# Earlier token-list readback and matmul in the expert phase, with the Vector engine's share and result-row work spread over later tiles

A Trainium2 kernel in raw Bass, reviewed for correctness before it was run.

## The reference

~~~python
import numpy as np
import jax
import jax.numpy as jnp
def _softmax(x, axis=-1):
    return jax.nn.softmax(x, axis=axis)
def _gelu(x):
    return jax.nn.gelu(x, approximate=True)
def _silu(x):
    return jax.nn.silu(x)
def _sigmoid(x):
    return jax.nn.sigmoid(x)
def _layernorm(x, axis=-1, eps=1e-05):
    m = jnp.mean(x, axis=axis, keepdims=True)
    v = jnp.var(x, axis=axis, keepdims=True)
    return (x - m) / jnp.sqrt(v + eps)
def _scatter_add(tgt, idx, src, axis=0):
    return tgt.at[idx].add(src)
def _segment_sum(src, seg, n):
    return jax.ops.segment_sum(src, seg, n)
kernel_name = 'mk_sandwich_d1_jaxref_r8_bd52fb'
def setup_inputs(seed: int=0):
    np.random.seed(seed)
    _w = jnp.asarray
    def _L0_attn_setup():
        import jax, jax.numpy as jnp
        import numpy as np
        B, S, E, H = (2, 256, 256, 16)
        NOPE, ROPE, VD = (128, 64, 128)
        QH = NOPE + ROPE
        LORA = 64
        ROPE_THETA = 10000.0
        EPS = 1e-06
        def _rope(xp, cos, sin):
            d2 = xp.shape[-1] // 2
            x1, x2 = (xp[..., :d2], xp[..., d2:])
            return jnp.concatenate([x1 * cos - x2 * sin, x2 * cos + x1 * sin], axis=-1)
        key = jax.random.key(seed)
        ks = jax.random.split(key, 5)
        sd = lambda n: 1.0 / np.sqrt(n)
        return {'x': jax.random.normal(ks[0], (B, S, E), jnp.float32), 'wq': jax.random.normal(ks[1], (E, H * QH), jnp.float32) * sd(E), 'wkv_a': jax.random.normal(ks[2], (E, LORA + ROPE), jnp.float32) * sd(E), 'wkv_b': jax.random.normal(ks[3], (LORA, H * (NOPE + VD)), jnp.float32) * sd(LORA), 'wo': jax.random.normal(ks[4], (H * VD, E), jnp.float32) * sd(H * VD), 'kv_norm_scale': jnp.ones((LORA,), jnp.float32)}
    _L0_attn_in = _L0_attn_setup()
    def _L0_ffn_setup():
        import jax, jax.numpy as jnp
        import numpy as np
        B, S, H = (1, 128, 256)
        F = 128
        E = 16
        K = 2
        NS = 1
        ROUTE_SCALE = 1.0
        key = jax.random.key(seed)
        ks = jax.random.split(key, 8)
        def w(k, shape, fan_in):
            return jax.random.normal(k, shape, jnp.float32) * fan_in ** (-0.5)
        return {'hidden_states': jax.random.normal(ks[0], (B, S, H), jnp.float32), 'gate_w': w(ks[1], (H, E), H), 'expert_bias': jnp.zeros((E,), jnp.float32), 'shared_gate_w': w(ks[2], (H, F * NS), H), 'shared_up_w': w(ks[3], (H, F * NS), H), 'shared_down_w': w(ks[4], (F * NS, H), F * NS), 'experts_gate_up': w(ks[5], (E, H, 2 * F), H), 'experts_down': w(ks[6], (E, F, H), F)}
    _L0_ffn_in = _L0_ffn_setup()
    _d = {'L0_attn_x': _L0_attn_in['x'], 'L0_attn_wq': _L0_attn_in['wq'], 'L0_attn_wkv_a': _L0_attn_in['wkv_a'], 'L0_attn_wkv_b': _L0_attn_in['wkv_b'], 'L0_attn_wo': _L0_attn_in['wo'], 'L0_attn_kv_norm_scale': _L0_attn_in['kv_norm_scale'], 'L0_ffn_gate_w': _L0_ffn_in['gate_w'], 'L0_ffn_expert_bias': _L0_ffn_in['expert_bias'], 'L0_ffn_shared_gate_w': _L0_ffn_in['shared_gate_w'], 'L0_ffn_shared_up_w': _L0_ffn_in['shared_up_w'], 'L0_ffn_shared_down_w': _L0_ffn_in['shared_down_w'], 'L0_ffn_experts_gate_up': _L0_ffn_in['experts_gate_up'], 'L0_ffn_experts_down': _L0_ffn_in['experts_down']}
    _x0 = _d['L0_attn_x']
    _d['L0_attn_x'] = jax.random.normal(jax.random.fold_in(jax.random.key(seed), 1), (1, 2048, 256), dtype=_x0.dtype)
    del _x0
    return _d
def reference(L0_attn_x, L0_attn_wq, L0_attn_wkv_a, L0_attn_wkv_b, L0_attn_wo, L0_attn_kv_norm_scale, L0_ffn_gate_w, L0_ffn_expert_bias, L0_ffn_shared_gate_w, L0_ffn_shared_up_w, L0_ffn_shared_down_w, L0_ffn_experts_gate_up, L0_ffn_experts_down):
    def _L0_attn_ref(x, wq, wkv_a, wkv_b, wo, kv_norm_scale):
        import jax, jax.numpy as jnp
        import numpy as np
        B, S, E, H = (2, 256, 256, 16)
        NOPE, ROPE, VD = (128, 64, 128)
        QH = NOPE + ROPE
        LORA = 64
        ROPE_THETA = 10000.0
        EPS = 1e-06
        def _rope(xp, cos, sin):
            d2 = xp.shape[-1] // 2
            x1, x2 = (xp[..., :d2], xp[..., d2:])
            return jnp.concatenate([x1 * cos - x2 * sin, x2 * cos + x1 * sin], axis=-1)
        b, s, _ = x.shape
        q = (x @ wq).reshape(b, s, H, QH).transpose(0, 2, 1, 3)
        q_nope, q_pe = (q[..., :NOPE], q[..., NOPE:])
        kva = x @ wkv_a
        ckv, k_pe = (kva[..., :LORA], kva[..., LORA:])
        ckv = ckv * jax.lax.rsqrt(jnp.mean(ckv * ckv, axis=-1, keepdims=True) + EPS)
        ckv = ckv * kv_norm_scale
        kv = (ckv @ wkv_b).reshape(b, s, H, NOPE + VD).transpose(0, 2, 1, 3)
        k_nope, v = (kv[..., :NOPE], kv[..., NOPE:])
        pos = jnp.arange(s, dtype=jnp.float32)
        inv = 1.0 / ROPE_THETA ** (jnp.arange(0, ROPE, 2, dtype=jnp.float32) / ROPE)
        ang = pos[:, None] * inv
        cos, sin = (jnp.cos(ang), jnp.sin(ang))
        q_pe = _rope(q_pe, cos, sin)
        k_pe = _rope(k_pe[:, None, :, :], cos, sin)
        qs = jnp.concatenate([q_nope, q_pe], axis=-1)
        ks_ = jnp.concatenate([k_nope, jnp.broadcast_to(k_pe, (b, H, s, ROPE))], axis=-1)
        scale = QH ** (-0.5)
        scores = jnp.einsum('bhqd,bhkd->bhqk', qs, ks_) * scale
        causal = jnp.tril(jnp.ones((s, s), dtype=bool))
        scores = jnp.where(causal, scores, jnp.finfo(scores.dtype).min)
        attn = jax.nn.softmax(scores, axis=-1)
        out = jnp.einsum('bhqk,bhkd->bhqd', attn, v)
        out = out.transpose(0, 2, 1, 3).reshape(b, s, H * VD)
        return out @ wo
    def _L0_ffn_ref(hidden_states, gate_w, expert_bias, shared_gate_w, shared_up_w, shared_down_w, experts_gate_up, experts_down):
        import jax, jax.numpy as jnp
        import numpy as np
        B, S, H = (1, 128, 256)
        F = 128
        E = 16
        K = 2
        NS = 1
        ROUTE_SCALE = 1.0
        b, s, h = hidden_states.shape
        x = hidden_states.reshape(-1, h)
        T = x.shape[0]
        router_logits = (x @ gate_w).astype(jnp.float32)
        scores = jax.nn.sigmoid(router_logits)
        _, selected = jax.lax.top_k(scores + expert_bias[None, :], K)
        top_scores = jnp.take_along_axis(scores, selected, axis=1)
        top_scores = top_scores / (top_scores.sum(-1, keepdims=True) + 1e-20)
        top_scores = top_scores * ROUTE_SCALE
        shared = jax.nn.silu(x @ shared_gate_w) * (x @ shared_up_w) @ shared_down_w
        comb = jnp.zeros((T, E), jnp.float32).at[jnp.arange(T)[:, None], selected].add(top_scores)
        routed = jnp.zeros_like(x)
        for e in range(E):
            gu = x @ experts_gate_up[e]
            g, u = jnp.split(gu, 2, axis=-1)
            routed = routed + comb[:, e:e + 1] * (jax.nn.silu(g) * u @ experts_down[e])
        return (shared + routed).reshape(b, s, h)
    x = L0_attn_x
    x = x + _layernorm(_L0_attn_ref(_layernorm(x, axis=-1), L0_attn_wq, L0_attn_wkv_a, L0_attn_wkv_b, L0_attn_wo, L0_attn_kv_norm_scale), axis=-1)
    x = x + _layernorm(_L0_ffn_ref(_layernorm(x, axis=-1), L0_ffn_gate_w, L0_ffn_expert_bias, L0_ffn_shared_gate_w, L0_ffn_shared_up_w, L0_ffn_shared_down_w, L0_ffn_experts_gate_up, L0_ffn_experts_down), axis=-1)
    return x
_drawn_inputs = setup_inputs
def setup_inputs(seed=0):
    import zlib
    import numpy as np
    out = dict(_drawn_inputs(seed))
    spreads = {'L0_attn_kv_norm_scale': (1.0, 0.2), 'L0_ffn_expert_bias': (0.0, 0.1)}
    factors = {}
    for name, (base, spread) in spreads.items():
        noise = np.random.default_rng([zlib.crc32(name.encode()), seed]).standard_normal(out[name].shape)
        drawn = base * np.exp(spread * noise) if base else spread * noise
        out[name] = jnp.asarray(drawn.astype(out[name].dtype))
    for name, factor in factors.items():
        out[name] = (out[name] * factor).astype(out[name].dtype)
    return out
~~~

## The kernel before

This version passed the check below.

Parts that the change does not touch are left out, as marked.

~~~python
from contextlib import ExitStack
import concourse.bass as bass
from concourse import mybir
F32 = mybir.dt.float32
F16 = mybir.dt.float16
BF16 = mybir.dt.bfloat16
U32 = mybir.dt.uint32
ALU = mybir.AluOpType
ACT = mybir.ActivationFunctionType
AX = mybir.AxisListType
P = 128
S, E = 2048, 256
NT = S // P
KE = E // P
H, NOPE, ROPE, VD, LORA = 16, 128, 64, 128, 64
QH = NOPE + ROPE
DK = LORA + ROPE
NP = H // 2
CQ = 512
NC = S // CQ
TC = CQ // P
HG = 4
QG = TC * H // HG
NE, F = 16, 128
NX = NE + 1
TOPK = 2
SHIFT_FROM = 2
MT = (TOPK * S + NE * (P - 1)) // P + 1
GT = NT + MT
XR = 4
SM_SCALE = float(QH) ** -0.5
LN_EPS, RMS_EPS = 1e-5, 1e-6
WS = 64.0
RAW = KE * 2 * F + E
LAG = 2
ST_RING, MX_RING, P_RING = 4, 2, 8
KT_AFTER, PE_AFTER = 7, 12
NEG = -1e30
OUT_PARTS = [(g, j, j + TC // 2) for g in range(NC) for j in (0, TC // 2)]
C_ID, C_COS, C_SIN = 0, P, P + NT * ROPE // 2
C_SEL = C_SIN + NT * ROPE
C_BLK = C_SEL + TC * P
C_IOTA = C_BLK
C_TOK = C_IOTA + NE
C_ROW = C_TOK + NT
C_TILE = C_ROW + 2
C_END = C_TILE + MT
def attention_moe(nc, x, wq, wkv_a, wkv_b, wo, kv_scale, gate_w, bias, sh_gate, sh_up, sh_down,
                  ex_gu, ex_down, c32_d, c16_d, out):
    with ExitStack() as ctx:
        def sb(name, shape, dt=F32):
            return ctx.enter_context(nc.sbuf_tensor(name, shape, dt))
        def sem(name):
            return ctx.enter_context(nc.semaphore(name))
# ... lines 55 to 62 left out
        WO = sb("WO", [P, NP, E])
# ... lines 64 to 93 left out
        res_i = sb("res_i", [P, NT, TOPK], U32)
        tok_i = sb("tok_i", [P, MT], U32)
        expert_i = sb("expert_i", [P, GT], U32)
        A = sb("A", [P, 8192])
        B = sb("B", [P, 4096])
        C = sb("C", [P, 4096])
        D = sb("D", [P, 4096])
# ... lines 101 to 117 left out
        scr = C[:, 1024:4096]
        mapf = D[:, 0:2 * P].rearrange("p (k c) -> p k c", k=2)
        sel_t = D[:, 512:512 + 2 * MT].rearrange("p (k m) -> p k m", k=2)
        xr, ysb, lnt, x1 = (B[:, i * TC * E:(i + 1) * TC * E].rearrange("p (t e) -> p t e", t=TC) for i in range(4))
        xn2h, xn2l = (D[:, i * CQ:(i + 1) * CQ].bitcast(F16).rearrange("p (k t) -> p k t", k=KE) for i in range(2))
# ... lines 123 to 126 left out
        OT = C[:, :]
# ... lines 128 to 146 left out
        xn2_d = nc.dram_tensor("xn2_rows", (S, E), F32, kind="Internal").ap()
        x1_d = nc.dram_tensor("x1_rows", (S, E), F32, kind="Internal").ap()
        res_d = nc.dram_tensor("results", (GT * P, E), F32, kind="Internal").ap()
        map_d = nc.dram_tensor("token_map", (NE * S, 1), F32, kind="Internal").ap()
        ps = ctx.enter_context(nc.psum_tensor("ps", [P, 8, 512], F32))
        BK_O, BK_M = 6, 7
# ... lines 153 to 179 left out
        map_zero, map_in, map_back, rows_out = map(sem, ("map_zero", "map_in", "map_back", "rows_out"))
        sel_ready, tok_ready, tok_done, res_ready = map(sem, ("sel_ready", "tok_ready", "tok_done", "res_ready"))
        row_in = [sem(f"row_in_{r}") for r in range(XR)]
        xg_in = [sem(f"xg_in_{r}") for r in range(XR)]
        res_out = [sem(f"res_out_{r}") for r in range(XR)]
        ex_ready, exh_done, exl_done, gu_ready, silu_done, h_ready, ht_ready, hh_done, hl_done, dn_done, yo_ready = map(
            sem, ("ex_ready", "exh_done", "exl_done", "gu_ready", "silu_done", "h_ready", "ht_ready", "hh_done",
                  "hl_done", "dn_done", "yo_ready"))
        own_in = [sem(f"own_in_{g}") for g in range(NC)]
        got_in = [sem(f"got_in_{k}") for k in range(len(OUT_PARTS))]
        shift_ready, normed, out_ready, out_done = map(sem, ("shift_ready", "normed", "out_ready", "out_done"))
        CR_EXP, CR_PV, CR_SUM, CR_MX, CR_L, CR_O, CR = ST_RING, P_RING, P_RING, MX_RING, 2, 1, 2
# ... lines 192 to 199 left out
        HR = ROPE // 2
        def pe_of(g):
            return qs[:, g, :].rearrange("p (h c) -> p h c", c=DK)[:, :, LORA:]
        def first_unit(qc):
            return sum(NP * units(q) for q in range(qc))
        x_tiles = x.rearrange("b (t p) e -> p (b t) e", p=P)
        out_tiles = out.rearrange("b (t p) e -> p (b t) e", p=P)
        xn2_tiles = xn2_d.rearrange("(t p) e -> p t e", p=P)
        x1_tiles = x1_d.rearrange("(t p) e -> p t e", p=P)
        res_tiles = res_d.rearrange("(t p) e -> p t e", p=P)
        gu_d = ex_gu.rearrange("e (k p) f -> e p k f", p=P)
        def parts_of(g, w):
            if g < 2:
                mem, k = A, 4 * g + w
            else:
                mem, k = ((WQh, WQl), (xnTh, xnTl))[g - 2][w // 2][:, :, :].rearrange("p k c -> p (k c)").bitcast(F32), w % 2
            return mem[:, k * TC * E:(k + 1) * TC * E].rearrange("p (t e) -> p t e", t=TC)
        block = ctx.enter_context(nc.Block())
        @block.sync
        def _(sp):
            for g in range(NC):
                tiles = slice(g * TC, (g + 1) * TC)
                sp.dma_start(xs[:, tiles, :], x_tiles[:, tiles, :]).then_inc(in_x[g], 16)
            sp.dma_start(wq_raw, wq.rearrange("(k p) (h c) -> p k h c", p=P, c=QH)).then_inc(in_wq, 16)
            sp.dma_start(wo_raw, wo.rearrange("(h p) e -> p h e", p=P)).then_inc(in_wo, 16)
            sp.wait_ge(in_const, 32)
            sp.dma_start(map_d.rearrange("(p b c) o -> p b (c o)", p=P, c=P // 2),
                         zerob.bitcast(F32).unsqueeze(1).broadcast_to([P, NE * S // P // (P // 2), P // 2])
                         ).then_inc(map_zero, 16)
            def load_expert(e, r):
                sp.wait_ge(raw_lo, e + 2)
                slot = 1 - r
                sp.dma_start(stage[:, slot, 0:KE * 2 * F].rearrange("p (k f) -> p k f", k=KE),
                             gu_d[e]).then_inc(raw_gu_in[slot], 16)
                sp.dma_start(stage[:, slot, KE * 2 * F:], ex_down[e]).then_inc(raw_dn_in[slot], 16)
            for qc in range(NC):
                tiles = slice(qc * TC, (qc + 1) * TC)
                if qc == NC - 1:
                    sp.wait_ge(q_ready, NC * QG)
                    for k in range(KE):
                        c = k * 2 * F
                        sp.dma_start(stage[:, 0, c:c + F], sh_gate[k * P:(k + 1) * P, :]).then_inc(shared_in, 16)
                        sp.dma_start(stage[:, 0, c + F:c + 2 * F], sh_up[k * P:(k + 1) * P, :]).then_inc(shared_in, 16)
                    sp.dma_start(stage[:, 0, KE * 2 * F:], sh_down).then_inc(shared_in, 16)
                    with sp.Fori(0, NE // 2) as i:
                        for r in range(2):
                            load_expert(2 * i + r, r)
                sp.wait_ge(pv_done, CR_PV + first_unit(qc + 1))
                sp.wait_ge(sum_done, CR_SUM + first_unit(qc + 1))
                sp.dma_start(xr, x_tiles[:, tiles, :]).then_inc(xr_in, 16)
                sp.wait_ge(xn2_ready, (qc + 1) * TC)
                sp.dma_start(xn2_tiles[:, tiles, :], lnt).then_inc(rows_out, 16)
                sp.dma_start(x1_tiles[:, tiles, :], x1).then_inc(rows_out, 16)
            def load_own(n):
                if n >= XR:
                    sp.wait_ge(ex_ready, n - XR + 1)
                sp.dma_start(xg[:, n % XR, :], xn2_tiles[:, n, :]).then_inc(row_in[n % XR], 16)
            def store(n, r):
                sp.wait_ge(yo_ready, CR + n + 1)
                sp.dma_start(res_tiles[:, n, :], yo[:, r, :]).then_inc(res_out[r], 16)
            sp.wait_ge(rows_out, 32 * NC)
            for n in range(XR):
                load_own(n)
            for n in range(XR, NT):
                load_own(n)
                if n - XR - 3 >= 0:
                    store(n - XR - 3, (n - XR - 3) % XR)
                if n == NT - 2:
                    sp.wait_ge(map_in, 16 * NT * TOPK)
                    sp.dma_start(mapf, map_d.rearrange("(k r c) o -> r k (c o)", k=2, c=P)).then_inc(map_back, 16)
            for n in range(NT - XR - 3, NT - XR):
                store(n, n % XR)
            for n in range(NT - XR, NT):
                store(n, n % XR)
            turns = MT // XR // NC
            for g in range(NC):
                tiles = slice(g * TC, (g + 1) * TC)
                a0 = NT // XR + turns * g
                for r in range(XR):
                    store(XR * a0 + r, r)
                if g == 0:
                    for r in range(XR):
                        sp.wait_ge(res_out[r], 16 + 16 * (NT // XR))
                sp.dma_start(parts_of(g, 0), res_tiles[:, tiles, :]).then_inc(own_in[g], 16)
                with sp.Fori(a0 + 1, a0 + turns) as a:
                    for r in range(XR):
                        store(XR * a + r, r)
                sp.dma_start(parts_of(g, 1), x1_tiles[:, tiles, :]).then_inc(own_in[g], 16)
            for g in range(NC):
                sp.wait_ge(out_ready, 2 * (g + 1))
                sp.dma_start(out_tiles[:, g * TC:(g + 1) * TC, :], parts_of(g, 0)).then_inc(out_done, 16)
            sp.wait_ge(out_done, 16 * NC)
        @block.gpsimd
        def _(pool):
            def add_up(qc, p, half):
                KT = TC * (qc + 1)
                n0 = first_unit(qc) + p * units(qc)
                pool.wait_ge(l_done, qc * NP + p + 1)
                for kt in range(1, KT):
                    c0 = max(kt - TC * qc, 0) * P
                    for s in range(2):
                        n, i = n0 + 2 * kt + s, 2 * kt + s
                        pool.wait_ge(exp_done, CR_EXP + n + 1)
                        acc = Pacc[:, half, s, :]
                        if kt == 1:
                            ins = nc.gpsimd.tensor_tensor(acc[:, c0:], Pr[:, s, c0:], Pr[:, i, c0:], ALU.add)
                            if c0:
                                ins = nc.gpsimd.tensor_copy(acc[:, 0:c0], Pr[:, s, 0:c0])
                            ins.then_inc(sum_done, 1 + 2 * s)
                        else:
                            pool.wait_ge(sum_done, CR_SUM + n - 1)
                            nc.gpsimd.tensor_tensor(acc[:, c0:], acc[:, c0:], Pr[:, i % P_RING, c0:],
                                                    ALU.add).then_inc(sum_done, 1)
            def rotate(qc, tile, g):
                n = qc * QG + tile * 4 + g
                pool.wait_ge(q_done, CR + n + 1)
                for dst, src in ((slice(0, HR), slice(HR, ROPE)), (slice(HR, ROPE), slice(0, HR))):
                    sine = sinT[:, qc * TC + tile, dst].unsqueeze(1).broadcast_to([P, 4, HR])
                    ins = nc.gpsimd.tensor_tensor(ropB[:, g % 2, :, dst], pe_of(g)[:, :, src], sine, ALU.mult)
                ins.then_inc(sin_done, 1)
                pool.wait_ge(sin_done, n + 1)
                pool.wait_ge(cos_done, n + 1)
                nc.gpsimd.tensor_tensor(pe_of(g), ropA[:, g % 2], ropB[:, g % 2], ALU.add).then_inc(rope_done, 1)
            def gather(dst, rows, index, done):
                nc.gpsimd.indirect_dma_start(
                    out=dst, out_offset=None, in_=rows,
                    in_offset=bass.IndirectOffsetOnAxis(ap=index, axis=0)).then_inc(done, 16)
            pool.wait_ge(in_const, 32)
            def scatter(qc, t, k):
                if t == qc * TC and k == 0:
                    if qc == 0:
                        pool.wait_ge(map_zero, 16)
# ... lines 332 to 335 left out
            for qc in range(NC):
# ... lines 337 to 339 left out
                if qc:
                    for k in range(TOPK):
                        for j in range(TC):
                            scatter(qc - 1, (qc - 1) * TC + j, k)
                with pool.Fori(0, NP // 2) as i:
                    add_up(qc, 2 * i, 0)
                    add_up(qc, 2 * i + 1, 1)
            for k in range(TOPK):
                for j in range(TC):
                    scatter(NC - 1, (NC - 1) * TC + j, k)
            pool.wait_ge(tok_ready, 1)
            for n in range(NT, GT):
                pool.wait_ge(ex_ready, n - XR + 1)
                gather(xg[:, n % XR, :], xn2_d, tok_i[:, n - NT:n - NT + 1], xg_in[n % XR])
            pool.wait_ge(res_ready, 1)
            for r in range(XR):
                pool.wait_ge(res_out[r], 16 + 16 * (GT // XR))
            for (g, first, n), got in zip(OUT_PARTS, got_in):
                for j in range(first, n):
# ... lines 359 to 361 left out
        def _(act):
# ... lines 363 to 407 left out
            def scores_to_probs(qc, p):
                KT = TC * (qc + 1)
# ... lines 410 to 441 left out
            for qc in range(NC):
# ... lines 443 to 467 left out
                if qc == NC - 1:
                    act.wait_ge(shared_in, 80)
                    copy(WEh[:, NE, :], stage[:, 0, :], WS).then_inc(raw_hi, 1)
                with act.Fori(0, NP) as p:
                    scores_to_probs(qc, p)
                def turned(j):
# ... lines 474 to 493 left out
            def silu(n, r):
                act.wait_ge(gu_ready, CR + n + 1)
                act.wait_ge(h_ready, n + 1)
                nc.scalar.activation(sg[:, r], ps[:, 2 + r, 0:F], ACT.Silu, scale=1 / WS).then_inc(silu_done, 1)
            def h_high(n, r):
                act.wait_ge(ht_ready, CR + n + 1)
                act.wait_ge(dn_done, n + 1)
                copy(hh[:, r], ps[:, 4 + r, 0:P]).then_inc(hh_done, 1)
            def result(n, r, turn):
                act.wait_ge(dn_done, CR + n + 1)
                act.wait_ge(res_out[r], 16 * (turn + 1))
                copy(yo[:, r, :], ps[:, 6 + r % 2, 0:E], 1 / WS).then_inc(yo_ready, 1)
            def step(n, r, a, k=None):
                if k is None or k < GT:
                    x_high(n, r % 2)
                if k is None or 0 <= k - 1 < GT:
                    silu(n - 1, (r - 1) % 2)
                if k is None or 0 <= k - 2 < GT:
                    h_high(n - 2, r % 2)
                if k is None or 0 <= k - 3 < GT:
                    result(n - 3, (r - 3) % XR, a - (r < 3))
            act.wait_ge(rows_out, 32 * NC)
            for k in range(XR):
                step(k, k, 0, k)
            with act.Fori(1, GT // XR) as a:
                for r in range(XR):
                    step(XR * a + r, r, a)
            for k in range(GT, GT + 3):
                step(k, k % XR, GT // XR, k)
            def last_norm(k, g, first, n):
                tiles = slice(g * TC + first, g * TC + n)
# ... lines 525 to 534 left out
        def _(dve):
# ... lines 536 to 540 left out
            V = nc.vector
# ... lines 542 to 548 left out
            for i, two_slots in enumerate((q_done, ql_done, exl_done, gu_ready, h_ready, ht_ready, hl_done, dn_done,
                                           yo_ready)):
                V.memset(mxp[:, 1, i // NC, i % NC:i % NC + 1], 0.0).then_inc(two_slots, CR)
            for r in range(XR):
                V.memset(mxp[:, 0, 2, r:r + 1], 0.0).then_inc(res_out[r], 16)
# ... lines 554 to 633 left out
            def cosines(qc, tile, g):
                n = qc * QG + tile * 4 + g
                dve.wait_ge(q_done, CR + n + 1)
                if not isinstance(n, int) or n >= 2:
                    dve.wait_ge(rope_done, n - 1)
# ... lines 639 to 656 left out
            def maxima(qc, p, j):
                U = units(qc)
# ... lines 659 to 679 left out
            def pair(qc, p, ahead=True, sums=None):
                KT, U = TC * (qc + 1), units(qc)
# ... lines 682 to 796 left out
            for qc in range(NC):
# ... lines 798 to 824 left out
                pair(qc, 0)
                with dve.Fori(1, NP - 1) as p:
                    pair(qc, p, sums=p - 1)
                pair(qc, NP - 1, ahead=False, sums=NP - 2)
# ... lines 829 to 844 left out
            end = ends[(NE.bit_length() - 1) % 2]
            which, col = scr[:, 1536:1536 + MT], scr[:, 1600:1600 + MT]
            def list_ends():
                link(V.tensor_scalar(scr_s[:, :], iota, float(P), None, ALU.mult))
                more = scr[:, 0:NE * NT].rearrange("p (e j) -> p e j", e=NE)
                link(V.tensor_tensor(more, counts[:, 0, :].unsqueeze(2).broadcast_to([P, NE, NT]),
                                     scr_s[:, :].unsqueeze(1).broadcast_to([P, NE, NT]), ALU.is_gt))
                link(V.tensor_reduce(n_tiles, more, AX.X, ALU.add))
                link(V.tensor_copy(ends[0], n_tiles))
                a, d = 0, 1
                while d < NE:
                    V.tensor_copy(ends[1 - a][:, 0:d], ends[a][:, 0:d])
                    link(V.tensor_tensor(ends[1 - a][:, d:], ends[a][:, d:], ends[a][:, 0:NE - d], ALU.add))
                    a, d = 1 - a, 2 * d
            def list_of_tile():
                done = scr[:, 512:512 + MT * NE].rearrange("p (m e) -> p m e", e=NE)
                link(V.tensor_tensor(done, end.unsqueeze(1).broadcast_to([P, MT, NE]),
                                     tile_id.unsqueeze(2).broadcast_to([P, MT, NE]), ALU.is_le))
                link(V.tensor_reduce(which, done, AX.X, ALU.add))
                link(V.tensor_tensor(done, done, n_tiles.unsqueeze(1).broadcast_to([P, MT, NE]), ALU.mult))
                link(V.tensor_reduce(col, done, AX.X, ALU.add))
            def list_columns():
                link(V.tensor_tensor(col, tile_id, col, ALU.subtract))
                link(V.scalar_tensor_tensor(out=col, in0=which, scalar=float(NT), in1=col, op0=ALU.mult, op1=ALU.add))
                link(V.tensor_scalar(col, col, float(NE * NT - 1), None, ALU.min))
                V.tensor_scalar(expert_i[:, NT:], which, float(NE - 1), None, ALU.min)
                for k in range(2):
                    ins = V.tensor_scalar(sel_t[:, k, :], col, row_id[:, k:k + 1], None, ALU.is_equal)
                ins.then_inc(sel_ready, 1)
            def result_rows():
                V.tensor_tensor(scr[:, 320:336], end, n_tiles, ALU.subtract)
                link(V.tensor_scalar(scr[:, 336:352], iota, -float(S), float(NT * P), ALU.mult, ALU.add))
                link(V.scalar_tensor_tensor(out=scr[:, 352:368], in0=scr[:, 320:336], scalar=float(P),
                                            in1=scr[:, 336:352], op0=ALU.mult, op1=ALU.add))
                shift = scr[:, 1792:1792 + TOPK * NT * NE].rearrange("p (k t e) -> p k t e", k=TOPK, t=NT)
                for k in range(TOPK):
                    ins = V.tensor_tensor(shift[:, k], pick[:, k], scr[:, 352:368].unsqueeze(1).broadcast_to([P, NT, NE]),
                                          ALU.mult)
                link(ins)
                moved = scr[:, 1700:1700 + NT * TOPK].rearrange("p (t k) -> p t k", k=TOPK)
                for k in range(TOPK):
                    ins = V.tensor_reduce(moved[:, :, k], shift[:, k], AX.X, ALU.add)
                link(ins)
                V.tensor_tensor(res_i[:, :, :], moved, where[:, :, :], ALU.add).then_inc(res_ready, 1)
            def x_low(n, r):
                dve.wait_ge(exh_done, n + 1)
                V.tensor_tensor(xgl[:, r], ps[:, r, 0:E].rearrange("p (k c) -> p k c", k=KE), xgh[:, r],
                                ALU.subtract).then_inc(exl_done, 1)
            def product(n, r):
                dve.wait_ge(silu_done, n + 1)
                dve.wait_ge(ht_ready, n + 1)
                V.scalar_tensor_tensor(out=hx[:, r], in0=ps[:, 2 + r, F:2 * F], scalar=1 / WS, in1=sg[:, r],
                                       op0=ALU.mult, op1=ALU.mult).then_inc(h_ready, 1)
            def h_low(n, r):
                dve.wait_ge(hh_done, n + 1)
                V.tensor_tensor(hl[:, r], ps[:, 4 + r, 0:P], hh[:, r], ALU.subtract).then_inc(hl_done, 1)
            def step(n, r, k=None):
                if k is None or k < GT:
                    x_low(n, r % 2)
                if k is None or 0 <= k - 1 < GT:
                    product(n - 1, (r - 1) % 2)
                if k is None or 0 <= k - 2 < GT:
                    h_low(n - 2, r % 2)
            for k in range(XR):
                step(k, k, k)
                if k > 0:
                    (list_ends, list_of_tile, list_columns)[k - 1]()
            with dve.Fori(1, NT // XR) as a:
                for r in range(XR):
                    step(XR * a + r, r)
            shares(NC - 1)
            result_rows()
            dve.wait_ge(tok_done, 1)
            V.tensor_copy(tok_i[:, :], ps[:, 7, 256:256 + MT]).then_inc(tok_ready, 1)
            with dve.Fori(NT // XR, GT // XR) as a:
                for r in range(XR):
                    step(XR * a + r, r)
            for k in range(GT, GT + 2):
                step(k, k % XR, k)
            def weighted(g, first, n):
                acc = parts_of(g, 0)
                for k in range(TOPK):
                    for j in range(first, n):
                        ins = V.scalar_tensor_tensor(out=acc[:, j], in0=parts_of(g, 2 + k)[:, j],
                                                     scalar=share[:, g * TC + j, k:k + 1], in1=acc[:, j],
                                                     op0=ALU.mult, op1=ALU.add)
                    link(ins)
                t0, t1 = g * TC + first, g * TC + n
                for t in range(t0, t1):
                    ins = V.bn_stats(st6[:, t, :], acc[:, t - g * TC])
                link(ins)
                for t in range(t0, t1):
                    ins = V.bn_aggr(mv[:, t, :], st6[:, t, :])
                link(ins)
                inv_std(t1, LN_EPS, src=mv[:, t0:t1, 1], first=t0)
                V.scalar_tensor_tensor(out=shiftb[:, t0:t1], in0=mv[:, t0:t1, 0], scalar=-1.0, in1=rstd[:, t0:t1],
                                       op0=ALU.mult, op1=ALU.mult).then_inc(shift_ready, 1)
            def residual(k, g, first, n):
                dve.wait_ge(normed, k + 1)
                acc = parts_of(g, 0)
                V.tensor_tensor(acc[:, first:n], acc[:, first:n], parts_of(g, 1)[:, first:n],
                                ALU.add).then_inc(out_ready, 1)
            for k, (g, first, n) in enumerate(OUT_PARTS):
                if first == 0:
                    dve.wait_ge(own_in[g], 32)
                dve.wait_ge(got_in[k], 16 * (n - first) * TOPK)
                weighted(g, first, n)
                if k:
                    residual(k - 1, *OUT_PARTS[k - 1])
            residual(len(OUT_PARTS) - 1, *OUT_PARTS[-1])
        @block.tensor
        def _(pe):
            T = nc.tensor
            def three(dst, ah, al, bh, bl, first=True, last=True):
                T.matmul(dst, ah, bh, start=first, stop=False)
                T.matmul(dst, ah, bl, start=False, stop=False)
                return T.matmul(dst, al, bh, start=False, stop=last)
            pe.wait_ge(in_const, 32)
            pe.wait_ge(small_lo, 1)
            for t in range(NT + 1):
                if t < NT:
                    pe.wait_ge(xn_ready, t + 1)
                    if t >= 2:
                        pe.wait_ge(xl_done, t - 1)
                    for k in range(KE):
                        ins = T.transpose(ps[:, t % 2, k * P:(k + 1) * P], xn[:, t % 2, k * P:(k + 1) * P], ident)
                    ins.then_inc(xt_ready, 1)
                if t > 0:
                    u = t - 1
                    pe.wait_ge(xl_done, u + 1)
                    if u >= 2:
                        pe.wait_ge(kva_done, u - 1)
                    for k in range(KE):
                        tok = slice(u * P, (u + 1) * P)
                        ins = three(ps[:, 2 + u % 2, 0:DK], xnTh[:, k, tok], xnTl[:, k, tok],
                                    wsmh[:, k, 0:DK], wsml[:, k, 0:DK], k == 0, k == KE - 1)
                    ins.then_inc(kva_ready, 1)
            pe.wait_ge(in_wq, 16)
            pe.wait_ge(in_wkvb, 16)
# ... lines 984 to 1031 left out
            for qc in range(NC):
# ... lines 1033 to 1063 left out
                KT, U = TC * (qc + 1), units(qc)
# ... lines 1065 to 1113 left out
                def pair(p, ahead):
# ... lines 1115 to 1135 left out
                    for kt in range(KT - LAG, KT):
                        values(p, kt)
                pe.wait_ge(ql_done, CR + (qc + 1) * QG)
                if qc:
                    pe.wait_ge(where_ready, qc)
# ... lines 1141 to 1145 left out
                if qc >= SHIFT_FROM:
                    for h in range(2):
                        spread(0, h)
                with pe.Fori(0, NP - 1) as p:
                    pair(p, True)
                pair(NP - 1, False)
# ... lines 1152 to 1174 left out
                        ins.then_inc(t2_ready, 1)
                turn_out(0)
                turn_on(0)
                turn_out(1)
                for j in range(TC):
                    if j + 1 < TC:
                        turn_on(j + 1)
                    if j + 2 < TC:
                        turn_out(j + 2)
                    pe.wait_ge(ont_ready, (qc * TC + j + 1) * 2)
                    if j >= 2:
                        pe.wait_ge(ysb_ready, qc * TC + j - 1)
                    for n in range(NP):
                        ins = T.matmul(ps[:, 4 + j % 2, 0:E], OnT[:, j % 2, n, :], WO[:, n, :],
                                       start=(n == 0), stop=(n == NP - 1))
                    ins.then_inc(mo_ready, 1)
            turn_xn2(NC - 1)
            logits(NC - 1)
            ranks(NC - 1)
            def turn_x(n, r, a, gathered):
                if gathered:
                    pe.wait_ge(xg_in[r], 16 * (a + 1 - NT // XR))
                else:
                    pe.wait_ge(row_in[r], 16 * (a + 1))
                pe.wait_ge(exl_done, n + 1)
                for k in range(KE):
                    ins = T.transpose(ps[:, r % 2, k * P:(k + 1) * P], xg[:, r, k * P:(k + 1) * P], ident)
                ins.then_inc(ex_ready, 1)
            def experts_of(a, tiles=2 * XR):
                return nc.values_load_multi_w_load_instructions(
                    expert_i[0:1, bass.ds((a - 1) * XR, tiles)], engines=[mybir.EngineType.PE],
                    min_val=0, max_val=NE,
                    skip_runtime_bounds_check_because="they are made as the least of a count and NE - 1")[1]
            def gate_up(n, r, e):
                pe.wait_ge(exl_done, CR + n + 1)
                pe.wait_ge(h_ready, n + 1)
                for k in range(KE):
                    w = slice(k * 2 * F, (k + 1) * 2 * F)
                    ins = three(ps[:, 2 + r, 0:2 * F], xgh[:, r, k], xgl[:, r, k], WEh[:, e, w], WEl[:, e, w],
                                k == 0, k == KE - 1)
                ins.then_inc(gu_ready, 1)
            def turn_h(n, r):
                pe.wait_ge(h_ready, CR + n + 1)
                pe.wait_ge(hl_done, n + 1)
                T.transpose(ps[:, 4 + r, 0:P], hx[:, r], ident).then_inc(ht_ready, 1)
            def down(n, r, e):
                pe.wait_ge(hl_done, CR + n + 1)
                pe.wait_ge(yo_ready, n + 1)
                w = slice(KE * 2 * F, KE * 2 * F + E)
                three(ps[:, 6 + r, 0:E], hh[:, r], hl[:, r], WEh[:, e, w], WEl[:, e, w]).then_inc(dn_done, 1)
            def step(n, r, a, experts, k=None, gathered=False):
                if k is None or k < GT:
                    turn_x(n, r, a, gathered)
                if k is None or 0 <= k - 1 < GT:
                    gate_up(n - 1, (r - 1) % 2, experts[XR + r - 1])
                if k is None or 0 <= k - 2 < GT:
                    turn_h(n - 2, r % 2)
                if k is None or 0 <= k - 3 < GT:
                    down(n - 3, (r - 3) % 2, experts[XR + r - 3])
            pe.wait_ge(raw_lo, 2 + NX)
            pe.wait_ge(where_ready, NC)
            shared = [NE] * 2 * XR
            for k in range(XR):
                step(k, k, 0, shared, k)
            with pe.Fori(1, NT // XR) as a:
                for r in range(XR):
                    step(XR * a + r, r, a, shared)
            pe.wait_ge(sel_ready, 1)
            pe.wait_ge(map_back, 16)
            pe.wait_ge(yo_ready, CR + NT - 3)
            for k in range(2):
                ins = T.matmul(ps[:, 7, 256:256 + MT], mapf[:, k, :], sel_t[:, k, :], start=(k == 0), stop=(k == 1))
            ins.then_inc(tok_done, 1)
            pe.wait_ge(tok_ready, 1)
            with pe.Fori(NT // XR, GT // XR) as a:
                experts = experts_of(a)
                for r in range(XR):
                    step(XR * a + r, r, a, experts, gathered=True)
            experts = experts_of(GT // XR, XR)
            for k in range(GT, GT + 3):
                step(k, k % XR, GT // XR, experts, k)
def constants():
    import numpy as np
    c = np.zeros((P, C_END), np.float32)
    c[:, C_ID:C_ID + P] = np.eye(P)
    pos = np.arange(S, dtype=np.float32)
    inv = np.float32(1.0) / np.float32(10000.0) ** (np.arange(0, ROPE, 2, dtype=np.float32) / np.float32(ROPE))
    ang = pos[:, None] * inv.astype(np.float32)
    cos, sin = np.cos(ang).astype(np.float32), np.sin(ang).astype(np.float32)
    c[:, C_COS:C_SIN] = cos.reshape(NT, P, ROPE // 2).transpose(1, 0, 2).reshape(P, -1)
    c[:, C_SIN:C_SEL] = np.concatenate([-sin, sin], 1).reshape(NT, P, ROPE).transpose(1, 0, 2).reshape(P, -1)
    sel = np.zeros((P, TC, P), np.float32)
    for b in range(TC):
        for a in range(4):
            sel[32 * a + np.arange(32), b, 32 * b + np.arange(32)] = 1
    c[:, C_SEL:C_BLK] = sel.reshape(P, -1)
    blk = np.zeros((P, TC, P), np.float32)
    for j in range(TC):
        blk[j, j] = -1
    c[:, C_IOTA:C_TOK] = np.arange(NE)
    c[:, C_TOK:C_ROW] = np.arange(P)[:, None] + P * np.arange(NT)
    c[:, C_ROW:C_TILE] = np.arange(P)[:, None] + P * np.arange(2)
    c[:, C_TILE:C_END] = np.arange(MT)
    row, col = np.arange(P)[:, None], np.arange(P)[None]
    ones4 = np.broadcast_to(row < TC, (P, P))
    b16 = np.concatenate([row == col, (col > row) * NEG, (col < row) * NEG, ones4, np.zeros((P, P)), row < col,
                          np.ones((P, P)), blk.reshape(P, -1)], 1)
    return c, (b16.astype(np.float32).view(np.uint32) >> 16).astype(np.uint16)
_INS = ['L0_attn_x', 'L0_attn_wq', 'L0_attn_wkv_a', 'L0_attn_wkv_b', 'L0_attn_wo', 'L0_attn_kv_norm_scale',
        'L0_ffn_gate_w', 'L0_ffn_expert_bias', 'L0_ffn_shared_gate_w', 'L0_ffn_shared_up_w',
        'L0_ffn_shared_down_w', 'L0_ffn_experts_gate_up', 'L0_ffn_experts_down']
def kernel(**inputs):
    import numpy as _np
    import concourse.bacc as _bacc
    from concourse import mybir as _mybir
    from concourse.bass_utils import run_bass_kernel_spmd as _run
    nc = _bacc.Bacc("TRN2", target_bir_lowering=False, num_devices=1)
    arrays, args = {}, []
    given = {name: _np.ascontiguousarray(inputs[name]) for name in _INS}
    given["table_f32"], given["table_bf16"] = constants()
    for name, a in given.items():
        arrays[f"in_{name}"] = a
        args.append(nc.dram_tensor(f"in_{name}", a.shape, _mybir.dt.from_np(a.dtype), kind="ExternalInput").ap())
    args.append(nc.dram_tensor("out_0", (1, S, E), F32, kind="ExternalOutput").ap())
    attention_moe(nc, *args)
    r = _run(nc, [arrays], core_ids=[0])
    return r.results[0]["out_0"]
~~~

## The change

The change takes the token-index work off the critical path between the 16 shared-expert tiles and the 48 routed tiles. The map is read back at tile 10, and the selection matmul runs after tile 11 into spare columns of PSUM bank 0. `tok_i` is therefore ready while tiles 12 to 15 still run, so GpSimd can start its gathers early. `shares(NC - 1)` and `result_rows()` move in between routed tiles, so the Vector engine no longer holds the pipeline at the boundary.

~~~diff
--- before.py
+++ after.py
@@ -263,9 +263,9 @@
             for n in range(XR, NT):
                 load_own(n)
                 if n - XR - 3 >= 0:
                     store(n - XR - 3, (n - XR - 3) % XR)
-                if n == NT - 2:
+                if n == NT - XR - 2:
                     sp.wait_ge(map_in, 16 * NT * TOPK)
                     sp.dma_start(mapf, map_d.rearrange("(k r c) o -> r k (c o)", k=2, c=P)).then_inc(map_back, 16)
             for n in range(NT - XR - 3, NT - XR):
                 store(n, n % XR)
@@ -908,16 +908,22 @@
             for k in range(XR):
                 step(k, k, k)
                 if k > 0:
                     (list_ends, list_of_tile, list_columns)[k - 1]()
-            with dve.Fori(1, NT // XR) as a:
+            with dve.Fori(1, NT // XR - 1) as a:
+                for r in range(XR):
+                    step(XR * a + r, r)
+            dve.wait_ge(tok_done, 1)
+            V.tensor_copy(tok_i[:, :], ps[:, 0, E:E + MT]).then_inc(tok_ready, 1)
+            with dve.Fori(NT // XR - 1, NT // XR + 3) as a:
                 for r in range(XR):
                     step(XR * a + r, r)
             shares(NC - 1)
+            with dve.Fori(NT // XR + 3, NT // XR + 7) as a:
+                for r in range(XR):
+                    step(XR * a + r, r)
             result_rows()
-            dve.wait_ge(tok_done, 1)
-            V.tensor_copy(tok_i[:, :], ps[:, 7, 256:256 + MT]).then_inc(tok_ready, 1)
-            with dve.Fori(NT // XR, GT // XR) as a:
+            with dve.Fori(NT // XR + 7, GT // XR) as a:
                 for r in range(XR):
                     step(XR * a + r, r)
             for k in range(GT, GT + 2):
                 step(k, k % XR, k)
@@ -1235,18 +1241,18 @@
             pe.wait_ge(where_ready, NC)
             shared = [NE] * 2 * XR
             for k in range(XR):
                 step(k, k, 0, shared, k)
-            with pe.Fori(1, NT // XR) as a:
+            with pe.Fori(1, NT // XR - 1) as a:
                 for r in range(XR):
                     step(XR * a + r, r, a, shared)
             pe.wait_ge(sel_ready, 1)
             pe.wait_ge(map_back, 16)
-            pe.wait_ge(yo_ready, CR + NT - 3)
             for k in range(2):
-                ins = T.matmul(ps[:, 7, 256:256 + MT], mapf[:, k, :], sel_t[:, k, :], start=(k == 0), stop=(k == 1))
+                ins = T.matmul(ps[:, 0, E:E + MT], mapf[:, k, :], sel_t[:, k, :], start=(k == 0), stop=(k == 1))
             ins.then_inc(tok_done, 1)
-            pe.wait_ge(tok_ready, 1)
+            for r in range(XR):
+                step(NT - XR + r, r, NT // XR - 1, shared)
             with pe.Fori(NT // XR, GT // XR) as a:
                 experts = experts_of(a)
                 for r in range(XR):
                     step(XR * a + r, r, a, experts, gathered=True)
~~~

## The check

The check is the build for the chip, then a run in the instruction-level simulator with its race detector on. The run must end, and the outputs must be finite and agree with the reference within bounds. The ways it can end:

A. it passes
B. a data race: two accesses to the same memory (SBUF, PSUM or DRAM) that nothing orders, a PSUM bank conflict among them
C. a semaphore race: a wait that different increments can meet, or an increment or clear that is not ordered with a wait and can change what the wait sees
D. deadlock or hang: instructions wait on each other for ever, whether the build finds the cycle, the simulator stops, or the run times out
E. NaN or inf turns up in an output or on the way
F. wrong values: finite, but they differ from the reference by more than the check allows
G. a read of memory that was never written or still holds another tile's data, or an access out of bounds
H. the build refuses the kernel: no space, an operand or instruction that the hardware rules do not allow, or a check of the builder such as low-precision accumulation
I. the chip stops the program with an error

## The review, before the run

Sizes: NT = 16, MT = 48, GT = 64, XR = 4, CR = 2. After x_low(m), `exl_done` stands at m + 3.

**Trip counts.** Vector runs tiles 0–3, 4–11, 12–27, 28–43 and 44–63, then two drain steps. PE runs 0–3, 4–11, an unrolled 12–15 with a = 3, then 16–63 and the drain. Both cover 64 tiles, and `row_in[r]` is asked for 16·4 at a = 3, which is right.

**Deadlock.** SP now waits for `map_in` at n = 10, after load_own(10) and store(3). The scatters run on GpSimd ahead of its `tok_ready` wait, and nothing visible makes them depend on expert tiles. `sel_ready` comes from Vector's step 3. Vector's step 11 needs turn_x(11), gate_up(10) and turn_h(9), all before the token matmul on PE. Result(7), needed by down(9), depends on store(3), which is before the map wait. No cycle found.

**mapf and sel_t in D.** The load is ordered by all 32 scatters through `map_in`, as before. Safe.

**tok_i, xg and expert_i.** Gather 16 waits for `tok_ready` and for `ex_ready` ≥ 13, so slot 0 has been read by turn_x(12). `expert_i` is covered by `sel_ready`. `result_rows` still precedes GpSimd's late need for `res_ready`. Safe.

**Late shares and result_rows.** They now run after tiles 27 and 43, while SP loads parts into A once store(19) has been issued. If `pick` or the score buffers lived in A this would race. `pick` must survive every attention chunk, so separate buffers are likely, but the declarations are not shown.

**Bank 0 before the token matmul.** The last bank 0 tile is 10. gate_up(10) waits for `exl_done` ≥ 13, so x_low(10) is done, and x_high(10) before it. The matmul enters an idle bank, and dropping the `yo_ready` wait is right because bank 7 is no longer used.

**Bank 0 after the token matmul.** This place deserves the least trust. The Vector engine reads `ps[:, 0, E:E + MT]` after `tok_done`. PE goes straight on to step 12, whose turn_x writes `ps[:, r % 2, ...]` with r = 0, again bank 0, columns 0–255.

- turn_x(12) has two waits. One is `row_in[0]` ≥ 64, a load whose own wait is `ex_ready` ≥ 9.
- The other is `pe.wait_ge(exl_done, n + 1)` = 13, which x_low(10) meets. gate_up(10) has already waited for that value.
- The copy stands on Vector after x_low(11), product(10) and h_low(9), so neither wait covers it.
- The old code had `pe.wait_ge(tok_ready, 1)` at this point. It is gone, and only GpSimd waits on `tok_ready` now.

The PE transposes into bank 0 and the Vector copy out of bank 0 are thus unordered, on the same 128 partitions. ACT's x_high(12) can also read bank 0 beside the copy, since it follows turn_x(12) and not the copy.

turn_x(14) would be safe. It needs `exl_done` ≥ 15, x_low(12), which follows the copy on Vector. The two-deep handshake therefore protects every later use of bank 0 but not the first.

The columns do not overlap, so the values alone might survive. The Trainium skill's "PSUM — Partial Sum Buffer" page says that a TensorE write and a VectorE access in one bank and quadrant collide even at disjoint columns, and must be ordered by bank. The old waits around bank 7 guarded just such disjoint columns.

**Numerics and written-bits.** The two-matmul group closes before the transposes begin. A later start clears bits, not data. Indices and dtypes are unchanged.

The repair is to put the wait for `tok_ready` back before turn_x(12), or to use a bank that the next steps leave alone.

Chances: A 13%, B 79%, C 2%, D 2%, E 0.5%, F 1.5%, G 1%, H 0.5%, I 0.5%.

Forecast: B.

## The result

The version failed with a data race.

~~~text
PsumBankConflict: PSUM bank conflict (core 0): DVE READ(ps) and the earlier PE WRITE(ps) both use PSUM bank 0, partitions 0-31, and nothing orders them: the earlier instruction is PE instruction #5787 and engine DVE is only synchronized with PE instructions through #5785. Two engines may not access one 2048-byte PSUM bank within the same 32-partition quadrant at the same time, reads included and whether or not their bytes overlap (here partitions 0-127 on PE and 0-127 on DVE): the bank is one single-ported RAM per partition and the hardware does not arbitrate. On trn2 the NEFF runs to completion and NRT reports TRAINIUM_NC_ERROR_TYPE_PSUM_COLLISION (NRT_EXEC_COMPLETED_WITH_ERR, code 1004), a colliding read can return corrupted data and a colliding Activation or DVE write is mostly dropped; measured for every pairing of a PE write, an Activation read or write and a DVE read or write in one block, clean across quadrants and across banks. Order the two with a semaphore wait, or put them on different banks. (neuron-cc's scheduler fences such pairs, in a pass concourse does not run; Tile serializes the accesses to each PSUM bank.)
Prior Instruction I-11404 :  PE Matmult out=[dt.float32@ps_set+128:[[4096, 128], [1, 128]]] in=[dt.float32@c32_set:[[2258, 128], [1, 128]], dt.float32@B_set+128:[[4096, 128], [1, 128]]] start_tensor_calc=True stop_tensor_calc=True is_transpose=True tile_size=(128, 128) tile_position=(0, 0)  update:S[ex_ready]++1
Current Instruction I-6162 : DVE TensorCopy wait:S[tok_done]>=1 out=[dt.uint32@tok_i_set:[[48, 128], [1, 48]]] in=[dt.float32@ps_set+256:[[4096, 128], [1, 48]]]  update:S[tok_ready]++1
~~~

## The repair

A later version passed the same check. Against the failing version:

~~~diff
--- before.py
+++ after.py
@@ -1240,22 +1240,24 @@
             pe.wait_ge(raw_lo, 2 + NX)
             pe.wait_ge(where_ready, NC)
             shared = [NE] * 2 * XR
             for k in range(XR):
                 step(k, k, 0, shared, k)
             with pe.Fori(1, NT // XR - 1) as a:
                 for r in range(XR):
                     step(XR * a + r, r, a, shared)
             pe.wait_ge(sel_ready, 1)
+            pe.wait_ge(exl_done, NT - XR + 1)
             pe.wait_ge(map_back, 16)
             for k in range(2):
                 ins = T.matmul(ps[:, 0, E:E + MT], mapf[:, k, :], sel_t[:, k, :], start=(k == 0), stop=(k == 1))
             ins.then_inc(tok_done, 1)
+            pe.wait_ge(tok_ready, 1)
             for r in range(XR):
                 step(NT - XR + r, r, NT // XR - 1, shared)
             with pe.Fori(NT // XR, GT // XR) as a:
                 experts = experts_of(a)
                 for r in range(XR):
                     step(XR * a + r, r, a, experts, gathered=True)
             experts = experts_of(GT // XR, XR)
             for k in range(GT, GT + 3):
                 step(k, k % XR, GT // XR, experts, k)
~~~

## Which parts matter

Each of these was run through the same check:

- only the part of the repair at lines 1249 to 1249 (from `pe.wait_ge(map_back, 16)`) of the failing version: failed with a data race, as before
- only the part of the repair at lines 1253 to 1253 (from `for r in range(XR):`) of the failing version: passed the check

## Why

**The fault.** The change moves the token matmul from bank 7 to bank 0, with `ps[:, 0, E:E + MT]` as its output. The Vector engine empties it with `V.tensor_copy(tok_i[:, :], ps[:, 0, E:E + MT]).then_inc(tok_ready, 1)`. The change also drops PE's `pe.wait_ge(tok_ready, 1)` after the matmul. PE then goes straight into the unrolled step for tile 12. Its `turn_x` transposes into `ps[:, r % 2, ...]` with r = 0, which is bank 0 again.

**Why no remaining wait orders the two.**
- `exl_done` starts at CR = 2, and each `x_low` adds 1, so x_low(m) leaves it at m + 3.
- turn_x(12) waits for `exl_done` ≥ 13, which x_low(10) supplies. PE already waited for that value in gate_up(10), at CR + 10 + 1 = 13.
- On the Vector engine the copy stands after the steps for tiles 4 to 11, so after x_low(11). A value given by x_low(10) says nothing about it.
- The other wait, on `row_in[0]`, counts SP's loads.

**How the message comes about.** The copy's wait is `tok_done` ≥ 1, so it is ordered after the token matmul and nothing later on PE. The prior instruction is a transpose writing `ps_set+128`, bank 0 columns 128 to 255, and it increments `ex_ready`. That is the k = 1 transpose of a `turn_x` with even r. The copy reads `ps_set+256` on the same 128 partitions.

The numbers fit the transpose pair just after the matmul: synchronised through #5785, conflict at #5787, two transposes per `turn_x` because KE = 2. This supposes that waits take no number, which the message does not say.

**The repair.** The runs of parts decide. Restoring `pe.wait_ge(tok_ready, 1)` before tiles 12 to 15 passed by itself. The copy increments `tok_ready` when it completes, so PE's next write to bank 0 follows the read. ACT's read of tile 12 is ordered too, provided x_high, whose body is left out, waits for that transpose. This is a real cure: it adds the missing order between reader and next writer.

The other added line, `pe.wait_ge(exl_done, NT - XR + 1)`, failed with a data race when applied alone. It asks for 16 − 4 + 1 = 13, the value gate_up(10) already waited for. It guards entry into bank 0, which was already ordered, and is redundant.

The repair does not restore the `yo_ready` wait; bank 7 is no longer used for the token matmul. The earlier map readback and the later `shares` and `result_rows` stay where the change put them, and the version with them passed.

**Not settled.** The review's other repair, a bank that the next steps leave alone, was not run. By the code no such bank exists: steps 12 and 13 write banks 0, 3, 4, 7 and 1, 2, 5, 6. The failing run reports one conflict. Whether the ACT read of tile 12 would also have been reported beside the copy is not shown, nor whether the simulated values would have differed.

## On a chip

Yes, whenever the two accesses overlap in time: the Trainium skill's "PSUM — Partial Sum Buffer" page reports that a TensorE write beside a VectorE read of one bank and quadrant raises `PSUM_COLLISION`, ends with status 1004 and mostly returns wrong data to the reader, disjoint columns included. By the code, the data at risk in the reported pair are the row indices in `tok_i`, which GpSimd uses for its gathers from `xn2_d`. No chip run of this kernel is shown.

## The review in hindsight

The forecast was right, and it named the pair of accesses that the tool reported. The deciding step was to ask what turn_x(12) really waits for, with numbers: "The other is `pe.wait_ge(exl_done, n + 1)` = 13, which x_low(10) meets." Placing the copy after x_low(11) then showed that the two-deep handshake could not cover it. Treating entry into the bank and exit from it as two separate questions also held up: the added `exl_done` wait concerns entry, and it changed nothing when run alone.

One sentence was too mild: "The columns do not overlap, so the values alone might survive." The PSUM skill page it went on to cite also says that colliding readers mostly get wrong data, at disjoint columns too. That bears on the harm on a chip, not on the letter.

The doubt over late `shares` and `result_rows` running beside loads into A was left open for want of declarations. The version with only the `tok_ready` wait restored passed with those moves in place.

## What to carry to other kernels

When a scratch result moves into spare columns of a PSUM bank that a pipeline rotates through, order it by bank: find each other engine's next access to that bank, reads included, and check that its wait covers the scratch read. Put the semaphore's numbers in, because an n-deep handshake vouches for the tile n steps back and not for an extra read slipped in later. Before deleting a wait that used to follow such a read, ask which engine's next access it also held back.
